# A change to a kernel

A Trainium2 kernel in raw Bass. Each change is traced through the code before it is run; then its result is given, and at the end why.

## The inputs

From the reference program:

~~~python
kernel_name = 'mk_flamingo_gated_d2_seqx_r4_518ec2'
~~~

The reference program's inputs, by name, type and shape:

~~~text
x: float32 [16, 256, 256]
ctx_1024: float32 [16, 120, 256]
mask_BxS2_bk0: bool [16, 120]
g_xattn: float32 [2]
g_ffn: float32 [2]
L0_xattn_rms_scale: float32 [256]
L0_xattn_q_w: float32 [4, 256, 64]
L0_xattn_kv_w: float32 [2, 1, 256, 64]
L0_xattn_out_w: float32 [4, 64, 256]
L0_ffn_w_gate: float32 [704, 256]
L0_ffn_w_up: float32 [704, 256]
L0_ffn_w_down: float32 [256, 704]
L1_xattn_Wq: float32 [256, 256]
L1_xattn_bq: float32 [256]
L1_xattn_Wk: float32 [256, 256]
L1_xattn_bk: float32 [256]
L1_xattn_Wv: float32 [256, 256]
L1_xattn_bv: float32 [256]
L1_xattn_Wo: float32 [256, 256]
L1_xattn_bo: float32 [256]
L1_ffn_Wr: float32 [256, 8]
L1_ffn_br: float32 [8]
L1_ffn_W1: float32 [8, 256, 1024]
L1_ffn_b1: float32 [8, 1024]
L1_ffn_W2: float32 [8, 256, 1024]
L1_ffn_b2: float32 [8, 1024]
L1_ffn_W3: float32 [8, 1024, 256]
L1_ffn_b3: float32 [8, 256]
~~~

## The kernel

This version passes the check below. Parts that the changes do not touch are left out, as marked.

~~~python
import numpy as np
import concourse.bass as bass
from concourse import mybir
from contextlib import ExitStack
NB, T, D = 16, 256, 256
P = 128
NT, NK = T // P, D // P
S = 120
H0, K0 = 4, 64
H1, K1 = 16, 16
PITCH = 32
FF0 = 704
NF0 = -(-FF0 // P)
HALF0 = FF0 // 2
BLK = 16
# ... lines 16 to 25 left out
C_ID, C_TRI, C_CQ, C_SQ = 0, 128, 256, 512
C_CK, C_SK, C_IOTA, C_BASE, C_PID = 768, 888, 1008, 1016, 1024
C_G = 1032
C_N = C_G + 48
def shape_constants():
# ... lines 31 to 33 left out
    half = K0 // 2
# ... lines 35 to 47 left out
def gated_stack(nc, x, ctx, mask, g_x, g_f, rms_scale, q_w, kv_w, out_w, w_gate, w_up, w_down,
# ... lines 49 to 57 left out
    with es:
# ... lines 59 to 72 left out
        C = sb("C", [P, C_N])
# ... lines 74 to 103 left out
        wo1 = sb("wo1", [P, 2, NK, D], f16)
# ... lines 105 to 109 left out
        bo_h = sb("bo_h", [1, 2, D], f16)
# ... lines 111 to 113 left out
        ct = sb("ct", [S, 2, D])
# ... lines 115 to 119 left out
        a_z = sb("a_z", [P, NT, D])
# ... lines 121 to 134 left out
        a_c = a_pt[:, 0, 0:2].rearrange("s h q -> s (h q)")
        a_rd = sb("a_rd", [P, NT, H0])
        a_o, a_ot = a_z, a_zt
        x2 = sb("x2", [P, 2, NT, D])
        f_st = sb("f_st", [P, 2, 8])
        f_rv = sb("f_rv", [P, 2])
        f_rs = sb("f_rs", [P, 2])
        f_z = sb("f_z", [P, NT, D])
        f_qs = sb("f_qs", [P, 3, NT * D // BLK])
        f_sg = sb("f_sg", [P, 2, HALF0])
        f_h = share(1, NT, FF0)
        f_hs = sb("f_hs", [P, NT, 3, FF0 // BLK])
        f_hm = share(1, NT, FF0)
        f_m = f_hm[:, 0, 0:NT * D]
        f_xt = f_hm[:, 1, 0:NK * T].bitcast(f16).rearrange("p (h k t) -> p h k t", h=2, k=NK)
        f_ht = sb("f_ht", [P, 2, NF0, T], f16)
        x3 = sb("x3", [P, 2, NT, D])
        zeros = x3[:, 1]
        cb = sb("cb", [S, 2, D])
# ... lines 154 to 156 left out
        b_z = sb("b_z", [P, NT, D])
        b_zt = sb("b_zt", [P, 2, NK, T], f16)
        b_ct = sb("b_ct", [P, 2, NK, S], f16)
# ... lines 160 to 167 left out
        b_o, b_ot = b_z, b_zt
# ... lines 169 to 214 left out
        bank = [es.enter_context(nc.psum_tensor(f"bank{i}", [P, 512], f32)) for i in range(8)]
# ... lines 216 to 228 left out
        A = Signals()
        (A.x_in0, A.x_in1, A.chain, A.stats, A.rsqrt, A.z, A.c, A.pen, A.zt, A.ct, A.zt_hi, A.zt_lo, A.ct_hi,
         A.ct_lo, A.q_mm, A.kv_mm, A.q, A.k, A.v, A.s_mm, A.mx, A.rd, A.sub, A.exp, A.pt_mm, A.pt, A.pv_mm,
         A.o, A.ot_mm, A.ot_hi, A.ot, A.out_mm, A.done) = (
            sem(f"a_{n}") for n in (
                "x_in0 x_in1 chain stats rsqrt z c pen zt ct zt_hi zt_lo ct_hi ct_lo q_mm kv_mm q k v s_mm mx "
                "rd sub exp pt_mm pt pv_mm o ot_mm ot_hi ot out_mm done").split())
        B = Signals()
        (B.c_in0, B.c_in1, B.chain, B.stats, B.rsqrt, B.z, B.zt, B.ct, B.zt_hi, B.zt_lo, B.ct_hi, B.ct_lo,
         B.q_mm, B.k_mm, B.q, B.k, B.v_mm, B.v, B.s_mm, B.mx, B.rd, B.sub, B.exp, B.pt_mm, B.pt, B.pv_mm, B.o,
         B.ot_mm, B.ot_hi, B.ot, B.out_mm, B.done, B.acc_out0, B.acc_out1) = (
            sem(f"b_{n}") for n in (
                "c_in0 c_in1 chain stats rsqrt z zt ct zt_hi zt_lo ct_hi ct_lo q_mm k_mm q k v_mm v s_mm mx rd "
                "sub exp pt_mm pt pv_mm o ot_mm ot_hi ot out_mm done acc_out0 acc_out1").split())
        F = Signals()
        (F.chain, F.stats, F.rsqrt, F.z, F.v, F.m, F.t, F.xt, F.xt_hi, F.xt_lo, F.gu_mm, F.silu, F.h, F.hq,
         F.hq_mm, F.hq_hi, F.hq_lo, F.d_mm, F.done, F.pool) = (
            sem(f"f_{n}") for n in (
                "chain stats rsqrt z v m t xt xt_hi xt_lo gu_mm silu h hq hq_mm hq_hi hq_lo d_mm done pool").split())
        R = Signals()
        (R.chain, R.stats, R.rsqrt, R.z, R.zt_mm, R.zt, R.hi, R.row_ok, R.out0, R.out1, R.free, R.lg_mm,
         R.diff, R.e, R.oneh, R.rank_mm, R.pair, R.done, R.sc0, R.sc1, R.pair_free, R.rank) = (
            sem(f"r_{n}") for n in (
                "chain stats rsqrt z zt_mm zt hi row_ok out0 out1 free lg_mm diff e oneh rank_mm pair done sc0 "
                "sc1 pair_free rank").split())
        W = Signals()
        (W.in_, W.split, W.out) = (
            sem(f"w_{n}") for n in (
                "in_ split out").split())
        M = Signals()
        (M.empty, M.zeros, M.table, M.ids0, M.x_in, M.xt_mm, M.xt, M.ab_mm, M.silu, M.h, M.hi, M.lo, M.y_mm,
         M.y, M.yw, M.scat, M.w0, M.w1, M.cur, M.copied, M.all_in, M.dve_ts, M.expert) = (
            sem(f"m_{n}") for n in (
                "empty zeros table ids0 x_in xt_mm xt ab_mm silu h hi lo y_mm y yw scat w0 w1 cur copied "
                "all_in dve_ts expert").split())
        class Chain:
            def __init__(self, eng, s, per):
                self.eng, self.s, self.per, self.n = eng, s, per, 0
# ... lines 267 to 272 stand in the diff
                ins.then_inc(self.s, 1)
            def wait(self, n=None):
                self.eng.wait_ge(self.s, self.base + (self.n if n is None else n))
            def hold(self):
                held(self.eng, self.s, self.base + self.n)
        def blocks(ap):
            return ap.rearrange("p (n k) -> p n k", k=BLK)
# ... lines 280 to 300 stand in the diff
            if before and FIRST_LOOP in before:
                before[FIRST_LOOP]()
            with eng.Fori(0, (END_LOOP - FIRST_LOOP) // 2) as i:
                for j in range(2):
                    step(stages, i * 2 + (FIRST_LOOP + j), (FIRST_LOOP + j) % 2, False)
            for s in range(END_LOOP, STEPS):
                step(stages, s, s % 2, True)
        def tok_rows(t, b):
            return t[bass.ds(b * T, T)].rearrange("(t p) d -> p t d", p=P)
        def load_a(sp, b, p):
            s_in = (A.x_in0, A.x_in1)[p]
            sp.dma_start(xin[:, p], x[b].rearrange("(t q) d -> q t d", q=P)).then_inc(s_in, 16)
            sp.dma_start(ct[:, p], ctx[b]).then_inc(s_in, 16)
# ... lines 314 to 328 left out
        def _(sp):
            sp.dma_start(C[:, :], consts).then_inc(consts_in, 16)
# ... lines 331 to 363 left out
            def load(s, odd):
                if isinstance(s, int) and not 1 <= s + 1 < NB + 2:
                    return
                if not isinstance(s, int) or (s >= 1 and s + 1 < NB):
                    sp.wait_ge(A.done, s)
                    load_a(sp, s + 1, (odd + 1) % 2)
                if not isinstance(s, int) or s >= 1:
                    if not isinstance(s, int) or s >= 3:
                        sp.wait_ge(B.done, s - 2)
                    p = (odd + 1) % 2
                    sp.dma_start(cb[:, p], ctx[s - 1]).then_inc((B.c_in0, B.c_in1)[p], 16)
            def weights(b, p):
                if not isinstance(b, int) or b >= 1:
                    sp.wait_ge(W.split, b * 6)
                    sp.dma_start(w_dst(b - 1), w_hl[:, :, :, :].rearrange("p c h n -> p (c h n)")).then_inc(W.out, 16)
                for j in range(3):
                    c = 3 * p + j
                    dst = w_st[:, j] if c < 4 else w_st[:, j].rearrange("p (j n) -> p j n", n=D)
                    sp.dma_start(dst, w_src(c, b, p)).then_inc(W.in_, 16)
            def x_out(b, p):
                sp.wait_ge(B.done, b + 1)
                sp.dma_start(tok_rows(acc, b), x3[:, p]).then_inc((B.acc_out0, B.acc_out1)[p], 16)
# ... lines 386 to 391 left out
            steps(sp, {"load": load, "W": weights, "B.out": x_out, "R.rank": rows_out})
            sp.wait_ge(W.split, 6 * NB)
            sp.dma_start(w_dst(NB - 1), w_hl[:, :, :, :].rearrange("p c h n -> p (c h n)")).then_inc(W.out, 16)
            sp.wait_ge(wB_done, 1)
            sp.wait_ge(b12_done, 1)
            sp.wait_ge(W.out, 16 * NB)
# ... lines 398 to 412 left out
        def _(pool):
            pool.sem_inc(M.expert, 2)
            pool.sem_inc(R.free, 2)
            pool.sem_inc(R.done, 1)
# ... lines 417 to 420 left out
            def pow_(G, rv, rs, n):
                def stage(b, p):
# ... lines 423 to 430 stand in the diff
                pool.tensor_tensor(v, v, m, ALU.subtract).then_inc(F.pool, 1)
                pool.wait_ge(F.pool, b * 3 + n + 1)
                pool.tensor_tensor(blocks(v), blocks(v), over(scale, BLK), ALU.mult).then_inc(F.hq, 1)
            def f_ht(t):
                def stage(b, p):
                    dequantise(b, 1 + t, f_h[:, t], f_hm[:, t], f_hs[:, t, 0])
                return stage
            def weights(b, p):
                pool.wait_ge(W.in_, b * 48 + 48)
                if not isinstance(b, int) or b >= 1:
                    pool.wait_ge(W.out, b * 16)
                pool.sem_inc(ticks, 1)
                for j in range(3):
                    if j:
                        held(pool, W.split, b * 6 + 2 * j)
                    pool.tensor_scalar(w_hl[:, j, 0], w_st[:, j], 1.0, 1.0, ALU.mult, ALU.mult).then_inc(W.split, 1)
                    pool.wait_ge(W.split, b * 6 + 2 * j + 1)
                    pool.tensor_tensor(w_hl[:, j, 1], w_st[:, j], w_hl[:, j, 0], ALU.subtract).then_inc(W.split, 1)
            def scatter(b, p):
# ... lines 450 to 455 left out
                            out=slots, out_offset=bass.IndirectOffsetOnAxis(ap=r_at[:, p, c, t:t + 1], axis=0),
                            in_=r_pair[:, p, c, t], in_offset=None).then_inc((R.sc0, R.sc1)[p], 16)
# ... lines 458 to 464 stand in the diff
            pool.wait_ge(W.out, 16 * NB)
            for s in (R.out0, R.out1, B.acc_out0, B.acc_out1):
# ... lines 467 to 497 left out
        def _(act):
            act.wait_ge(consts_in, 80)
            act.activation(gate[:, :], g_raw[:, :], ACT.Tanh).then_inc(gates_done, 1)
            def split_hi(G, src, hi, ready, done):
                def stage(b):
                    held(act, ready, b + 1)
                    act.activation(hi, src, ACT.Copy).then_inc(done, 1)
                return stage
            def a_t(b, p):
                held(act, A.zt, b + 1)
                act.activation(a_zt[:, 0].rearrange("p k t -> p (k t)"), bank[0][:, :], ACT.Copy).then_inc(A.zt_hi, 1)
                held(act, A.ct, b + 1)
                act.activation(a_ct[:, 0].rearrange("p k t -> p (k t)"), bank[1][:, 0:NK * S], ACT.Copy).then_inc(A.ct_hi, 1)
            def rounds(G, n, ex, sx, pt, tb):
                def make(k):
                    def stage(b, p):
                        if 1 <= k <= n:
                            held(act, G.pt_mm, b * n + k)
                            act.activation(pt[:, (k - 1) % 2].rearrange("s h q -> s (h q)"), tb[0:S, :], ACT.Copy).then_inc(G.pt, 1)
                        if k < n:
                            held(act, G.sub, b * n + k + 1)
                            act.activation(ex[:, k % 2], sx[:, k % 2], ACT.Exp).then_inc(G.exp, 1)
                    return stage
# ... lines 521 to 523 left out
            def out_t(G, ot, bk):
                def stage(b, p):
                    held(act, G.ot_mm, b + 1)
                    act.activation(ot[:, 0].rearrange("p k t -> p (k t)"), bk[:, :], ACT.Copy).then_inc(G.ot_hi, 1)
                return stage
            def f_t(b, p):
                held(act, F.xt, b + 1)
                act.activation(f_xt[:, 0].rearrange("p k t -> p (k t)"), bank[6][:, :], ACT.Copy).then_inc(F.xt_hi, 1)
            def f_gu(n):
                def stage(b, p):
                    held(act, F.gu_mm, b * 4 + n + 1)
                    act.activation(f_sg[:, n % 2], bank[6][:, 0:HALF0], ACT.Silu).then_inc(F.silu, 1)
                return stage
            def f_ht_(t):
                def stage(b, p):
                    held(act, F.hq_mm, b * 2 + t + 1)
                    c = slice(t * P, (t + 1) * P)
                    act.activation(f_ht[:, 0, 0:4, c], bank[6][:, :].rearrange("p (c q) -> p c q", c=4), ACT.Copy)
# ... lines 542 to 558 stand in the diff
                    last = act.activation(b_q[:, c], src, ACT.Identity, bias=bqk[:, c:c + 1])
                last.then_inc(B.q, 1)
            def r_t(b, p):
# ... lines 562 to 565 left out
                act.activation(r_zt[:, :, :].rearrange("p k t -> p (k t)"), bank[5][:, :], ACT.Copy).then_inc(R.zt, 1)
            def r_logit(b, p):
                held(act, R.diff, b + 1)
                act.activation(r_e[:, :], r_d[:, :], ACT.Exp).then_inc(R.e, 1)
            def prep_f():
                for n in range(7):
# ... lines 572 to 576 left out
                    else:
                        c = 2 * (n - 4)
                        rows_ = P if n < 6 else FF0 - 5 * P
# ... lines 580 to 586 stand in the diff
            steps(act, stages, {1: prep_f})
            act.wait_ge(b12_t, 1)
            act.activation(b12[:, :, :, :].rearrange("p a e c -> p (a e c)"), bank[0][:, 0:P], ACT.Copy).then_inc(b12_done, 1)
# ... lines 590 to 614 left out
        def _(dve):
# ... lines 616 to 620 left out
            def split(src, hi, lo):
                link(dve.tensor_copy(hi, src))
                link(dve.tensor_tensor(lo, src, hi, ALU.subtract))
# ... lines 624 to 629 left out
            link(dve.tensor_copy(tri[:, :], C[:, C_TRI:C_TRI + P]))
            link(dve.tensor_copy(ident_h[:, :], ident))
            link(dve.tensor_copy(r_cnt[:, :], C[:, C_BASE:C_BASE + NE]))
            link(dve.tensor_copy(r_tok[:, :], C[:, C_PID:C_PID + NT]))
# ... lines 634 to 638 left out
            split(st_q[:, :, :, :], wqa[:, 0], wqa[:, 1])
            hk = K0 // 2
            for k in range(NK):
                for d in range(2):
                    split(st_kv[:, 0, k], wka[:, 0, k, d], wka[:, 1, k, d])
                split(st_kv[:, 1, k], wv0[:, 0, k], wv0[:, 1, k])
            for i in range(2):
                for k in range(NK):
                    for half in range(2):
                        to, of = slice(half * hk, (half + 1) * hk), slice((1 - half) * hk, (2 - half) * hk)
# ... lines 649 to 652 left out
            split(st_o[:, :, :], wo0[:, 0], wo0[:, 1])
            dve.sem_inc(wA_done, 1)
            def quantise_prep(src, w):
                nb = w // BLK
                v, m = src, qt_w[:, 0:w]
# ... lines 658 to 668 left out
            def prep_f():
# ... lines 670 to 676 left out
                for n_ in range(7):
                    dve.wait_ge(wF_hi, n_ + 1)
                    if n_ < 4:
                        w, k = (wg, wu)[n_ // 2], n_ % 2
                        link(dve.tensor_tensor(w[:, 1, k, 0:512], bank[6][:, :], w[:, 0, k, 0:512], ALU.subtract))
                        link(dve.tensor_tensor(w[:, 1, k, 512:FF0], bank[7][:, 0:FF0 - 512], w[:, 0, k, 512:FF0], ALU.subtract))
                    else:
                        c = 2 * (n_ - 4)
                        r_ = P if n_ < 6 else FF0 - 5 * P
# ... lines 686 to 688 left out
            def prep_b():
# ... lines 690 to 696 left out
                for i, w in enumerate((wq1, wk1)):
                    for k in range(NK):
                        split(st1[:, i, k].rearrange("p (h d) -> p h d", d=K1), w[:, 0, k, :, 0:K1], w[:, 1, k, :, 0:K1])
                split(st1[:, 2], wv1[:, 0], wv1[:, 1])
                split(st1[:, 3], wo1[:, 0], wo1[:, 1])
                split(bo_f[:, :], bo_h[:, 0], bo_h[:, 1])
                split(bk_f[:, :, :].rearrange("o h d -> o (h d)"), bk_h[:, 0], bk_h[:, 1])
                dve.sem_inc(wB_done, 1)
            ca = Chain(dve, A.chain, 12)
            cf = Chain(dve, F.chain, 16)
            cb_ = Chain(dve, B.chain, 4)
            cr = Chain(dve, R.chain, 20)
# ... lines 709 to 724 left out
            def a_ln(b, p):
                ca.start(b)
                dve.wait_ge((A.x_in0, A.x_in1)[p], (b - p) * 24 + 48)
                for t in range(NT):
                    ca.link(dve.bn_stats(a_st[:, t, 0:6], xin[:, p, t]))
                ca.link(dve.bn_stats(a_st[0:S, 2, 0:6], ct[:, p]))
                ca.hold()
                for t in range(NT):
                    ca.link(dve.bn_aggr(a_st[:, t, 6:8], a_st[:, t, 0:6]))
                ca.link(dve.bn_aggr(a_st[0:S, 2, 6:8], a_st[0:S, 2, 0:6]))
                ca.wait()
                ca.link(dve.tensor_scalar(a_rv[:, 0:NT], a_st[:, 0:NT, 7], 1.0 + 1e-6, 1e-11, ALU.mult, ALU.add))
                ca.link(dve.scalar_tensor_tensor(a_rv[0:S, 2:3], a_st[0:S, 2, 6:7], a_st[0:S, 2, 6:7], a_st[0:S, 2, 7:8],
                                                 ALU.mult, ALU.add))
                ca.wait()
# ... lines 740 to 742 left out
                for t in range(NT):
                    last = dve.tensor_scalar(a_z[:, t], xin[:, p, t], a_st[:, t, 6:7], a_rs[:, t:t + 1], ALU.subtract, ALU.mult)
                last.then_inc(A.z, 1)
                dve.tensor_scalar(a_c, ct[:, p], a_rs[0:S, 2:3], None, ALU.mult).then_inc(A.c, 1)
            def low(lo, bk, hi, ready, done, v):
                dve.wait_ge(ready, v)
                dve.tensor_tensor(lo, bk, hi, ALU.subtract).then_inc(done, 1)
            def flat(ap):
                return ap.rearrange("p k t -> p (k t)")
            def a_t(b, p):
# ... lines 753 to 758 stand in the diff
                ca.link(dve.tensor_tensor(a_t1[:, :, :], bank[0][:, :].rearrange("p (c t) -> p c t", c=2), table(C_CQ, T, 2), ALU.mult))
                ca.link(dve.tensor_tensor(a_t2[:, :, :], bank[2][:, :].rearrange("p (c t) -> p c t", c=2), table(C_SQ, T, 2), ALU.mult))
                dve.wait_ge(A.kv_mm, b + 1)
                ca.link(dve.tensor_tensor(a_k1[:, :], bank[1][:, 0:S], C[:, C_CK:C_CK + S], ALU.mult))
                ca.link(dve.tensor_tensor(a_k2[:, :], bank[1][:, S:2 * S], C[:, C_SK:C_SK + S], ALU.mult))
                dve.tensor_copy(a_v[:, 0:K0], bank[1][0:S, 2 * S:2 * S + K0]).then_inc(A.v, 1)
                ca.wait(ca.n - 2)
                dve.tensor_tensor(a_q[:, :, :], a_t1[:, :, :], a_t2[:, :, :], ALU.add).then_inc(A.q, 1)
                ca.wait()
# ... lines 768 to 771 left out
            def rounds(G, n, sbk, pbk, mx, sx, rd, o, heads, width):
                def make(k):
                    def stage(b, p):
                        if k < n:
                            dve.wait_ge(G.s_mm, b * n + k + 1)
                            s4 = sbk[:, 0:QUAD * S].rearrange("p (h s) -> p h s", h=QUAD)
                            dve.tensor_reduce(mx[:, k % 2], s4, AX.X, ALU.max).then_inc(G.mx, 1)
                            dve.wait_ge(G.mx, b * n + k + 1)
                            dve.tensor_tensor(sx[:, k % 2], s4, over(mx[:, k % 2], S), ALU.subtract).then_inc(G.sub, 1)
                        r = k - 2
                        per = n // NT
                        if r >= 0 and r % per == per - 1:
                            t = r // per
                            dve.wait_ge(G.pv_mm, b * NT + t + 1)
                            pv = pbk[:, 0:heads * (width + 1)].rearrange("p (h d) -> p h d", h=heads)
                            dve.reciprocal(rd[:, t], pv[:, :, width]).then_inc(G.rd, 1)
                            dve.wait_ge(G.rd, b * NT + t + 1)
                            dve.tensor_tensor(o[:, t].rearrange("p (h d) -> p h d", h=heads), pv[:, :, 0:width],
                                              over(rd[:, t], width), ALU.mult).then_inc(G.o, 1)
                    return stage
                return make
            ra = rounds(A, RA, bank[0], bank[2], a_mx, a_sx, a_rd, a_o, H0, K0)
            rb = rounds(B, RB, bank[3], bank[5], b_mx, b_sx, b_rd, b_o, H1, K1)
            def out_t(G, ot, bk):
                def stage(b, p):
                    low(flat(ot[:, 1]), bk[:, :], flat(ot[:, 0]), G.ot_hi, G.ot, b + 1)
                return stage
            def add_out(G, x_new, x_old, bk):
                def stage(b, p):
                    dve.wait_ge(G.out_mm, b + 1)
                    if G is B:
                        dve.wait_ge(M.zeros, 32)
# ... lines 804 to 819 stand in the diff
                dve.scalar_tensor_tensor(v, v, BELOW, m, ALU.mult, ALU.add).then_inc(F.t, 1)
            def f_ln(b, p):
# ... lines 822 to 829 stand in the diff
                def stage(b, p):
                    t, half = divmod(n_, 2)
# ... lines 832 to 840 stand in the diff
                    held(dve, F.hq_hi, b * 2 + t + 1)
                    c = slice(t * P, (t + 1) * P)
                    r_ = FF0 - 5 * P
                    dve.tensor_tensor(f_ht[:, 1, 0:4, c], bank[6][:, :].rearrange("p (c q) -> p c q", c=4), f_ht[:, 0, 0:4, c], ALU.subtract)
                    dve.tensor_tensor(f_ht[:, 1, 4, c], bank[7][:, 0:P], f_ht[:, 0, 4, c], ALU.subtract)
                    dve.tensor_tensor(f_ht[0:r_, 1, 5, c], bank[7][0:r_, P:2 * P], f_ht[0:r_, 0, 5, c], ALU.subtract).then_inc(F.hq_lo, 1)
                return stage
            def f_d(b, p):
                dve.wait_ge(F.d_mm, b + 1)
                dve.tensor_tensor(x2[:, p], x1[:, p], bank[6][:, :].rearrange("p (t d) -> p t d", t=NT), ALU.add).then_inc(F.done, 1)
            def b_ln(b, p):
# ... lines 852 to 859 stand in the diff
                dve.tensor_tensor(b_v[:, :, 0:K1], bank[4][0:S, 0:D].rearrange("s (h d) -> s h d", h=H1),
                                  bvb[:, :].rearrange("s (h d) -> s h d", h=H1), ALU.add).then_inc(B.v, 1)
            def r_ln(b, p):
                cr.start(b)
                dve.wait_ge(B.done, b + 1)
                normalise(R, cr, b, x3[:, p], r_z, r_st, r_rv, r_rs, 1.0, 1e-5)
            def r_t(b, p):
# ... lines 867 to 872 stand in the diff
                for t in range(NT):
                    cr.link(dve.max(r_top[:, t], r_lg[:, t]))
                cr.wait()
                dve.tensor_tensor(r_d[:, :], r_top[:, :, 1], r_top[:, :, 0], ALU.subtract).then_inc(R.diff, 1)
                for t in range(NT):
                    cr.link(dve.max_index(r_idx[:, t], r_top[:, t], r_lg[:, t]))
                cr.wait()
                cr.link(dve.tensor_copy(r_if[:, :, :], r_idx[:, :, :]))
                cr.wait()
                iota = C[:, C_IOTA:C_IOTA + NE].unsqueeze(1).to_broadcast([P, NT, NE])
                for c in range(2):
                    cr.link(dve.tensor_tensor(r_m[:, c], iota, over(r_if[:, :, c], NE), ALU.is_equal))
# ... lines 885 to 890 stand in the diff
                cr.wait()
                cr.link(dve.tensor_tensor(r_cnt[:, :], bank[5][:, NT * NE:(NT + 1) * NE], r_cnt[:, :], ALU.add))
                for c in range(2):
                    last = dve.tensor_tensor(r_pick[:, c], r_m[:, c], r_sl[:, :, :], ALU.mult)
                cr.link(last)
                cr.wait()
                cr.link(dve.tensor_reduce(r_slot[:, :, :], r_pick[:, :, :, :], AX.X, ALU.add))
                dve.wait_ge(R.e, b + 1)
                cr.link(dve.tensor_scalar(r_w[:, 0], r_e[:, :], 1.0, None, ALU.add))
                cr.wait()
                cr.link(dve.reciprocal(r_w[:, 0], r_w[:, 0]))
                cr.wait()
# ... lines 903 to 905 left out
                cr.link(dve.tensor_tensor(r_w[:, 1], r_w[:, 0], r_e[:, :], ALU.mult))
                for c in range(2):
                    dve.tensor_copy(r_pair[:, p, c, :, 0], r_tok[:, :])
                cr.wait()
                dve.tensor_scalar(pw[:, 1, :, 1], r_w[:, 1], gate[:, 3:4], None, ALU.mult)
                cr.link(dve.tensor_copy(r_at[:, p], r_slot[:, :, :]))
                cr.wait()
                dve.tensor_scalar(r_tok[:, :], r_tok[:, :], float(T), None, ALU.add).then_inc(R.pair, 1)
# ... lines 914 to 925 stand in the diff
            link(dve.tensor_scalar(m_tmp[:, 1, 0:NE], m_tmp[:, 0, 0:NE], TILE - 1.0, 1.0 / TILE, ALU.add, ALU.mult))
            link(dve.tensor_scalar(m_tmp[:, 1, 0:NE], m_tmp[:, 1, 0:NE], 0.5 - 0.5 / TILE, 12582912.0, ALU.subtract, ALU.add))
# ... lines 928 to 931 left out
            g_ = C[0:1, C_G:C_G + 48]
            dve.wait_ge(W.out, 16 * NB)
# ... lines 934 to 970 left out
        def _(pe):
            def three(o, lh, rh, ll, rl, start, stop):
# ... lines 973 to 996 stand in the diff
                for w, bk in ((wqa, bank[0]), (wqb, bank[2])):
                    for c in range(2):
# ... lines 999 to 1010 left out
            def rounds(G, n, sbk, tbk, pbk, q, kk, v, ex, pt, heads, width, v_ready):
                per = n // NT
                rows_h = PITCH if G is B else K0
                side = P // rows_h
                def make(k):
                    def stage(b, p):
                        if k < n:
                            t, h0 = k // per, (k % per) * QUAD
                            if k == 0:
                                pe.wait_ge(G.q, b + 1)
                                pe.wait_ge(G.k, b + 1)
                                if G is A:
                                    pe.wait_ge(A.pen, b + 1)
                            else:
                                pe.wait_ge(G.sub, b * n + k)
                            if G is A:
                                pe.matmul(sbk[:, 0:QUAD * S], ones_bf[0:1, :], a_pen[:, :].unsqueeze(1).to_broadcast([1, QUAD, S]),
                                          start=True, stop=False)
                            for c in range(h0 // side, (h0 + QUAD) // side):
                                at = (c * side - h0) * S
                                kc = kk[:, c] if G is B else kk
                                last = pe.matmul(sbk[:, at:at + side * S], q[:, c, t * P:(t + 1) * P], kc[:, :, :] if G is A else kc,
                                                 start=G is B, stop=G is B or at > 0)
                            last.then_inc(G.s_mm, 1)
                        if 1 <= k <= n:
                            pe.wait_ge(G.exp, b * n + k)
                            if k >= 2:
                                pe.wait_ge(G.pt, b * n + k - 1)
                            elif k == 1:
                                pe.wait_ge(v_ready, b + 1)
                            for j in range(QUAD):
                                last = pe.transpose(tbk[0:S, j * P:(j + 1) * P], ex[:, (k - 1) % 2, j], ident)
                            last.then_inc(G.pt_mm, 1)
                        if k >= 2:
                            r = k - 2
                            t, h0 = r // per, (r % per) * QUAD
                            pe.wait_ge(G.pt, b * n + r + 1)
                            if t >= 1 and r % per == 0:
                                pe.wait_ge(G.o, b * NT + t)
                            for j in range(QUAD):
                                h = h0 + j
                                va = v[:, h] if G is B else v[:, :]
                                last = pe.matmul(pbk[:, h * (width + 1):(h + 1) * (width + 1)], pt[:, r % 2, j], va, start=True, stop=True)
                            if r % per == per - 1:
                                last.then_inc(G.pv_mm, 1)
                    return stage
# ... lines 1057 to 1059 left out
            def out_t(G, o, bk):
                def stage(b, p):
                    pe.wait_ge(G.o, b * NT + NT)
                    for k in range(NK):
                        for t in range(NT):
                            last = pe.transpose(bk[:, k * T + t * P:k * T + (t + 1) * P], o[:, t, k * P:(k + 1) * P], ident)
                    last.then_inc(G.ot_mm, 1)
                return stage
            def out_mm(G, ot, w, bk, bias):
                def stage(b, p):
                    pe.wait_ge(G.ot, b + 1)
                    for t in range(NT):
                        o, c = bk[:, t * D:(t + 1) * D], slice(t * P, (t + 1) * P)
                        if bias is not None:
                            pe.matmul(o, ones_h[:, :], bias[:, 0], start=True, stop=False)
                            pe.matmul(o, ones_h[:, :], bias[:, 1], start=False, stop=False)
                        for k in range(NK):
                            last = three(o, ot[:, 0, k, c], w[:, 0, k], ot[:, 1, k, c], w[:, 1, k],
                                         k == 0 and bias is None, k == NK - 1)
                    last.then_inc(G.out_mm, 1)
                return stage
            def f_t(b, p):
                pe.wait_ge(F.hq, b * 3 + 1)
                pe.wait_ge(wF_done, 7)
                for k in range(NK):
                    for t in range(NT):
                        last = pe.transpose(bank[6][:, k * T + t * P:k * T + (t + 1) * P], f_z[:, t, k * P:(k + 1) * P], ident)
                last.then_inc(F.xt, 1)
            def f_gu(n):
                def stage(b, p):
                    t, half = divmod(n, 2)
                    if n == 0:
                        pe.wait_ge(F.xt_lo, b + 1)
                    else:
                        pe.wait_ge(F.h, b * 4 + n)
                    c, f = slice(t * P, (t + 1) * P), slice(half * HALF0, (half + 1) * HALF0)
                    for w, bk in ((wg, bank[6]), (wu, bank[7])):
                        for k in range(NK):
                            last = three(bk[:, 0:HALF0], f_xt[:, 0, k, c], w[:, 0, k, f], f_xt[:, 1, k, c], w[:, 1, k, f], k == 0, k == NK - 1)
                    last.then_inc(F.gu_mm, 1)
                return stage
            def f_ht_(t):
                def stage(b, p):
                    pe.wait_ge(F.hq, b * 3 + t + 2)
                    if t:
                        pe.wait_ge(F.hq_lo, b * 2 + t)
                    else:
                        pe.wait_ge(F.h, b * 4 + 4)
                    for c in range(NF0):
                        w = min(P, FF0 - c * P)
                        bk = bank[6] if c < 4 else bank[7]
                        last = pe.transpose(bk[0:w, (c % 4) * P:(c % 4 + 1) * P], f_h[:, t, c * P:c * P + w], ident)
                    last.then_inc(F.hq_mm, 1)
                return stage
            def f_d(b, p):
                pe.wait_ge(F.hq_lo, b * 2 + 2)
                for t in range(NT):
                    q = slice(t * P, (t + 1) * P)
                    for c in range(NF0):
                        w = min(P, FF0 - c * P)
# ... lines 1120 to 1126 stand in the diff
                    for i in range(2):
                        pe.matmul(bank[4][:, c * S:(c + 1) * S], bk_h[:, i, c * P:(c + 1) * P], ones_h[:, 0:S], start=i == 0, stop=False)
                    for k in range(NK):
# ... lines 1130 to 1135 stand in the diff
                    o = bank[3 + 2 * (c // 2)][:, (c % 2) * T:(c % 2 + 1) * T]
                    for k in range(NK):
                        wh, wl = (wq1[:, i, k, 4 * c:4 * c + 4].rearrange("p h d -> p (h d)") for i in range(2))
                        last = three(o, wh, b_zt[:, 0, k], wl, b_zt[:, 1, k], k == 0, k == NK - 1)
                last.then_inc(B.q_mm, 1)
            def b_v_(b, p):
# ... lines 1142 to 1145 left out
            def r_t(b, p):
# ... lines 1147 to 1151 left out
            def r_logit(b, p):
                pe.wait_ge(R.zt, b + 1)
# ... lines 1154 to 1167 left out
            def prep_f():
                for n in range(7):
# ... lines 1170 to 1172 left out
                    if n < 4:
                        st, k = (st_g, st_u)[n // 2], n % 2
                        for c in range(NF0):
                            w = min(P, FF0 - c * P)
                            bk = bank[6] if c < 4 else bank[7]
                            last = pe.transpose(bk[:, (c % 4) * P:(c % 4) * P + w], st[0:w, c, k * P:(k + 1) * P], C[0:w, C_ID:C_ID + w])
# ... lines 1179 to 1182 left out
                            for k in range(NK):
                                last = pe.transpose(bank[6][0:w, j * D + k * P:j * D + (k + 1) * P], st_d[:, k, c * P:c * P + w], ident)
# ... lines 1185 to 1191 stand in the diff
            stages.update({f"F.gu{k}": f_gu(k) for k in range(4)})
            steps(pe, stages, {1: prep_f})
# ... lines 1194 to 1240 left out
def kernel(**inputs):
# ... lines 1242 to 1253 left out
    for name, a in zip(("consts", "empty"), shape_constants()):
# ... lines 1255 to 1259 left out
~~~

## The check

Each version is built for the chip and then run in the instruction-level simulator with its race detector on. The run must end, and the outputs must be finite and agree with the reference within bounds. A version can fail by a data race, a semaphore race, a deadlock, NaN or inf, wrong values, a read of memory that it has not written, or a refusal by the build. The simulator fills memory that was never written with NaN and refuses most reads of bytes that still belong to an earlier tile. The race detector takes semaphore waits and drains, with what follows from them, as order. Queue order serves between TensorE's matmuls and transposes, except in the row-tile case below; on another engine it does not order a compute instruction's write after an earlier compute instruction's read, whatever the distance. It also counts as data races, when nothing orders them, two engines on one PSUM bank and 32-partition quadrant, reads included; two matmuls from different row tiles of one tiling mode into one bank and quadrant; and two Pool instructions in which different Q7 cores both read or both write the same 16 partitions, the cores being counted from each operand's start partition. A wait on an engine's compute instruction covers its earlier compute instructions. Most reads of SBUF or PSUM bytes last written under another tensor's name are refused, padding included.

## Change 1, to the kernel above

~~~diff
--- before.py
+++ after.py
@@ -267,6 +267,8 @@
             def start(self, b):
                 assert self.n in (0, self.per), self.n
                 self.base, self.n = b * self.per, 0
+            def go_on(self, b):
+                self.base = b * self.per
             def link(self, ins):
                 self.n += 1
                 assert self.n <= self.per, "chain"
@@ -280,21 +282,20 @@
         def over(ap, n):
             return ap.unsqueeze(2).to_broadcast([ap.shape[0], ap.shape[1], n])
         RA, RB = NT, NT * (H1 // QUAD)
-        ORDER = ["load", "R.ln", "A.ln", "F.ln", "B.ln", "R.t", "A.t", "F.t", "R.logit", "B.t", "A.qkv", "R.rank",
-                 "F.gu0", "B.qk", "A.r0", "F.gu1", "B.v", "A.r1", "F.gu2", "B.r0", "A.r2", "F.gu3", "B.r1", "A.r3",
-                 "W", "B.r2", "F.ht0", "B.r3", "A.ot", "F.ht1", "B.r4", "A.out", "B.r5", "F.d", "B.r6", "B.r7", "B.r8",
-                 "B.r9", "B.ot", "B.out"]
-        LAG = {"A": 0, "F": 1, "W": 1, "B": 2, "R": 3}
+        ORDER = ("load R.ln B.ct F.ln A.r0 B.k F.lnq R.t A.r1 B.v B.ln R.logit A.r2 F.t B.zt R.rank F.gu0 B.q "
+                 "F.gu1 F.gu2 F.q0a F.gu3 B.r0 F.q0b A.r3 F.q0c B.r1 F.q1a A.r4 F.q1b B.r2 F.q1c A.r5 B.r3 A.ot W "
+                 "F.ht0 B.r4 A.out A.ln F.ht1 B.r5 A.t F.d B.r6 A.qkv B.r7 B.r8 B.r9 B.ot B.out").split()
+        LAG = {"A": 0, "F": 1, "W": 1, "B": 2, "R": 3, "A.ln": -1, "A.t": -1, "A.qkv": -1}
         FIRST_LOOP, END_LOOP, STEPS = 3, 15, NB + 3
         def step(stages, s, odd, static):
             for name in ORDER:
-                lag = LAG.get(name[0], 0)
+                lag = LAG.get(name, LAG.get(name[0], 0))
                 if static and name != "load" and not 0 <= s - lag < NB:
                     continue
                 if name in stages:
                     stages[name](s - lag, (odd - lag) % 2)
         def steps(eng, stages, before=None):
-            for s in range(FIRST_LOOP):
+            for s in range(-1, FIRST_LOOP):
                 if before and s in before:
                     before[s]()
                 step(stages, s, s % 2, True)
@@ -423,8 +424,7 @@
                     pool.wait_ge(G.stats, b + 1)
                     pool.tensor_tensor(rs[:, 0:n], rv[:, 0:n], mhalf[:, 0:n], ALU.pow).then_inc(G.rsqrt, 1)
                 return stage
-            def f_ln(b, p):
-                pow_(F, f_rv, f_rs, 2)(b, p)
+            def f_lnq(b, p):
                 dequantise(b, 0, f_z[:, :, :].rearrange("p t d -> p (t d)"), f_m, f_qs[:, 0])
             def dequantise(b, n, v, m, scale):
                 pool.wait_ge(F.t, b * 3 + n + 1)
@@ -458,7 +458,7 @@
                 pool.wait_ge((R.sc0, R.sc1)[p], (b - p) * 32 + 64)
                 pool.sem_inc(R.pair_free, 1)
             steps(pool, {"A.ln": pow_(A, a_rv, a_rs, 3), "B.ln": pow_(B, b_rv, b_rs, 2), "R.ln": pow_(R, r_rv, r_rs, 2),
-                         "F.ln": f_ln, "F.ht0": f_ht(0), "F.ht1": f_ht(1), "W": weights, "R.rank": scatter})
+                         "F.ln": pow_(F, f_rv, f_rs, 2), "F.lnq": f_lnq, "F.ht0": f_ht(0), "F.ht1": f_ht(1), "W": weights, "R.rank": scatter})
             pool.wait_ge(R.sc0, 64 * NB // 2)
             pool.wait_ge(R.sc1, 64 * NB // 2)
             pool.wait_ge(M.zeros, 32)
@@ -542,17 +542,19 @@
                     act.activation(f_ht[:, 0, 4, c], bank[7][:, 0:P], ACT.Copy)
                     act.activation(f_ht[0:FF0 - 5 * P, 0, 5, c], bank[7][0:FF0 - 5 * P, P:2 * P], ACT.Copy).then_inc(F.hq_hi, 1)
                 return stage
-            def b_t(b, p):
+            def b_zt_(b, p):
                 held(act, B.zt, b + 1)
                 act.activation(b_zt[:, 0].rearrange("p k t -> p (k t)"), bank[3][:, :], ACT.Copy).then_inc(B.zt_hi, 1)
+            def b_ct_(b, p):
                 held(act, B.ct, b + 1)
                 act.activation(b_ct[:, 0].rearrange("p k t -> p (k t)"), bank[4][:, 0:NK * S], ACT.Copy).then_inc(B.ct_hi, 1)
-            def b_qk(b, p):
+            def b_k_(b, p):
                 held(act, B.k_mm, b + 1)
                 for j in range(QUAD):
                     h = slice(PITCH * j, PITCH * (j + 1))
                     last = act.activation(b_k[h, :, j], bank[4][h, 0:QUAD * S].rearrange("p (c s) -> p c s", c=QUAD), ACT.Copy)
                 last.then_inc(B.k, 1)
+            def b_q_(b, p):
                 held(act, B.q_mm, b + 1)
                 for c in range(QUAD):
                     src = bank[3 + 2 * (c // 2)][:, (c % 2) * T:(c % 2 + 1) * T]
@@ -580,7 +582,7 @@
                         act.activation(wd[:, 0, c], bank[6][:, 0:D], ACT.Copy)
                         act.activation(wd[0:rows_, 0, c + 1], bank[6][0:rows_, D:2 * D], ACT.Copy).then_inc(wF_hi, 1)
             stages = {"A.t": a_t, "A.ot": out_t(A, a_ot, bank[0]), "F.t": f_t, "F.ht0": f_ht_(0), "F.ht1": f_ht_(1),
-                      "B.t": b_t, "B.qk": b_qk, "B.ot": out_t(B, b_ot, bank[3]), "R.t": r_t, "R.logit": r_logit}
+                      "B.zt": b_zt_, "B.ct": b_ct_, "B.k": b_k_, "B.q": b_q_, "B.ot": out_t(B, b_ot, bank[3]), "R.t": r_t, "R.logit": r_logit}
             stages.update({f"A.r{k}": ra(k) for k in range(RA + 2)})
             stages.update({f"B.r{k}": rb(k) for k in range(RB + 2)})
             stages.update({f"F.gu{n}": f_gu(n) for n in range(4)})
@@ -753,6 +755,7 @@
                 low(flat(a_zt[:, 1]), bank[0][:, :], flat(a_zt[:, 0]), A.zt_hi, A.zt_lo, b + 1)
                 low(flat(a_ct[:, 1]), bank[1][:, 0:NK * S], flat(a_ct[:, 0]), A.ct_hi, A.ct_lo, b + 1)
             def a_qkv(b, p):
+                ca.go_on(b)
                 def table(at, n, reps):
                     return C[:, at:at + n].unsqueeze(1).to_broadcast([P, reps, n])
                 dve.wait_ge(A.q_mm, b + 1)
@@ -804,16 +807,18 @@
                         held(dve, R.free, b + 1)
                     dve.tensor_tensor(x_new[:, p], x_old[:, p], bk[:, :].rearrange("p (t d) -> p t d", t=NT), ALU.add).then_inc(G.done, 1)
                 return stage
-            def quantise(v, m, sc, b, n):
+            def quantise_a(v, m, sc, b, n):
                 cf.link(dve.tensor_reduce(sc[:, 2], blocks(v), AX.X, ALU.max, apply_absolute_value=True))
                 cf.wait()
                 cf.link(dve.tensor_scalar(sc[:, 0], sc[:, 2], SIXTH, 1e-12, ALU.mult, ALU.max))
                 cf.wait()
                 dve.reciprocal(sc[:, 1], sc[:, 0]).then_inc(F.v, 1)
+            def quantise_b(v, m, sc, b, n):
                 dve.wait_ge(F.v, b * 3 + n + 1)
                 cf.link(dve.tensor_tensor(blocks(v), blocks(v), over(sc[:, 1], BLK), ALU.mult))
                 cf.wait()
                 cf.link(dve.tensor_scalar(m.bitcast(i32), v.bitcast(i32), 0x7F800000, None, ALU.bitwise_and))
+            def quantise_c(v, m, sc, b, n):
                 cf.wait()
                 dve.tensor_scalar(m, m, 1.0, ROUND, ALU.max, ALU.mult).then_inc(F.m, 1)
                 dve.wait_ge(F.m, b * 3 + n + 1)
@@ -822,8 +827,18 @@
                 cf.start(b)
                 dve.wait_ge(A.done, b + 1)
                 normalise(F, cf, b, x1[:, p], f_z, f_st, f_rv, f_rs, 1.0, 1e-5)
+            def f_lnq(b, p):
+                cf.go_on(b)
                 dve.wait_ge(F.z, b + 1)
-                quantise(f_z[:, :, :].rearrange("p t d -> p (t d)"), f_m, f_qs, b, 0)
+                for part in (quantise_a, quantise_b, quantise_c):
+                    part(f_z[:, :, :].rearrange("p t d -> p (t d)"), f_m, f_qs, b, 0)
+            def f_q(t, part):
+                def stage(b, p):
+                    cf.go_on(b)
+                    if part is quantise_a:
+                        dve.wait_ge(F.h, b * 4 + 2 * t + 2)
+                    part(f_h[:, t], f_hm[:, t], f_hs[:, t], b, 1 + t)
+                return stage
             def f_t(b, p):
                 low(flat(f_xt[:, 1]), bank[6][:, :], flat(f_xt[:, 0]), F.xt_hi, F.xt_lo, b + 1)
             def f_gu(n_):
@@ -832,9 +847,6 @@
                     dve.wait_ge(F.silu, b * 4 + n_ + 1)
                     dve.tensor_tensor(f_h[:, t, half * HALF0:(half + 1) * HALF0], f_sg[:, n_ % 2], bank[7][:, 0:HALF0],
                                       ALU.mult).then_inc(F.h, 1)
-                    if half == 1:
-                        dve.wait_ge(F.h, b * 4 + n_ + 1)
-                        quantise(f_h[:, t], f_hm[:, t], f_hs[:, t], b, 1 + t)
                 return stage
             def f_ht_(t):
                 def stage(b, p):
@@ -852,8 +864,9 @@
                 cb_.start(b)
                 dve.wait_ge(F.done, b + 1)
                 normalise(B, cb_, b, x2[:, p], b_z, b_st, b_rv, b_rs, 1.0, 1e-5)
-            def b_t(b, p):
+            def b_zt_(b, p):
                 low(flat(b_zt[:, 1]), bank[3][:, :], flat(b_zt[:, 0]), B.zt_hi, B.zt_lo, b + 1)
+            def b_ct_(b, p):
                 low(flat(b_ct[:, 1]), bank[4][:, 0:NK * S], flat(b_ct[:, 0]), B.ct_hi, B.ct_lo, b + 1)
             def b_v_(b, p):
                 dve.wait_ge(B.v_mm, b + 1)
@@ -867,6 +880,7 @@
                 dve.wait_ge(R.hi, b + 1)
                 dve.tensor_tensor(r_row[:, :, 1], r_z[:, :, :], r_row[:, :, 0], ALU.subtract).then_inc(R.row_ok, 1)
             def r_logit(b, p):
+                cr.go_on(b)
                 dve.wait_ge(R.lg_mm, b + 1)
                 cr.link(dve.tensor_copy(r_lg[:, :, :], bank[5][:, 0:NT * NE].rearrange("p (t e) -> p t e", t=NT)))
                 cr.hold()
@@ -885,6 +899,7 @@
                 cr.wait()
                 dve.tensor_tensor(r_mb[:, :, :], r_m[:, 0], r_m[:, 1], ALU.add).then_inc(R.oneh, 1)
             def r_rank(b, p):
+                cr.go_on(b)
                 dve.wait_ge(R.rank_mm, b + 1)
                 ranks = bank[5][:, 0:NT * NE].rearrange("p (t e) -> p t e", t=NT)
                 cr.link(dve.tensor_tensor(r_sl[:, :, :], ranks, r_cnt[:, :].unsqueeze(1).to_broadcast([P, NT, NE]), ALU.add))
@@ -914,12 +929,14 @@
                 dve.wait_ge(R.pair, b + 1)
                 dve.sem_inc(R.done, 1)
             stages = {"A.ln": a_ln, "A.t": a_t, "A.qkv": a_qkv, "A.ot": out_t(A, a_ot, bank[0]), "A.out": add_out(A, x1, xin, bank[1]),
-                      "F.ln": f_ln, "F.t": f_t, "F.ht0": f_ht_(0), "F.ht1": f_ht_(1), "F.d": f_d,
-                      "B.ln": b_ln, "B.t": b_t, "B.v": b_v_, "B.ot": out_t(B, b_ot, bank[3]), "B.out": add_out(B, x3, x2, bank[4]),
+                      "F.ln": f_ln, "F.lnq": f_lnq, "F.t": f_t, "F.ht0": f_ht_(0), "F.ht1": f_ht_(1), "F.d": f_d,
+                      "B.ln": b_ln, "B.zt": b_zt_, "B.ct": b_ct_, "B.v": b_v_, "B.ot": out_t(B, b_ot, bank[3]), "B.out": add_out(B, x3, x2, bank[4]),
                       "R.ln": r_ln, "R.t": r_t, "R.logit": r_logit, "R.rank": r_rank}
             stages.update({f"A.r{k}": ra(k) for k in range(RA + 2)})
             stages.update({f"B.r{k}": rb(k) for k in range(RB + 2)})
             stages.update({f"F.gu{k}": f_gu(k) for k in range(4)})
+            stages.update({f"F.q{t}{x}": f_q(t, part) for t in range(NT)
+                           for x, part in zip("abc", (quantise_a, quantise_b, quantise_c))})
             steps(dve, stages, {1: prep_f, 2: prep_b})
             cnt = r_cnt[:, :]
             link(dve.tensor_tensor(m_tmp[:, 0, 0:NE], cnt, C[:, C_BASE:C_BASE + NE], ALU.subtract))
@@ -973,24 +990,25 @@
                 pe.matmul(o, lh, rh, start=start, stop=False)
                 pe.matmul(o, ll, rh, start=False, stop=False)
                 return pe.matmul(o, lh, rl, start=False, stop=stop)
-            def transposes(G, z, c, c_part, bz, bc, z_ready, c_ready):
+            def z_t(G, z, bz, z_ready):
                 def stage(b, p):
                     pe.wait_ge(z_ready, b + 1)
                     for k in range(NK):
                         for t in range(NT):
                             last = pe.transpose(bz[:, k * T + t * P:k * T + (t + 1) * P], z[:, t, k * P:(k + 1) * P], ident)
                     last.then_inc(G.zt, 1)
-                    src = c(p)
-                    if c_part is None:
-                        pe.wait_ge(c_ready, b + 1)
-                    else:
-                        pe.wait_ge(c_part[p], (b - p) * 8 + 16)
-                    for k in range(NK):
-                        last = pe.transpose(bc[:, k * S:(k + 1) * S], src[:, k * P:(k + 1) * P], C[0:S, C_ID:C_ID + S])
-                    last.then_inc(G.ct, 1)
-                return stage
-            a_t = transposes(A, a_z, lambda p: a_c, None, bank[0], bank[1], A.z, A.c)
-            b_t = transposes(B, b_z, lambda p: cb[:, p], (B.c_in0, B.c_in1), bank[3], bank[4], B.z, None)
+                return stage
+            def c_t(G, src, bc):
+                for k in range(NK):
+                    last = pe.transpose(bc[:, k * S:(k + 1) * S], src[:, k * P:(k + 1) * P], C[0:S, C_ID:C_ID + S])
+                last.then_inc(G.ct, 1)
+            def a_t(b, p):
+                z_t(A, a_z, bank[0], A.z)(b, p)
+                pe.wait_ge(A.c, b + 1)
+                c_t(A, a_c, bank[1])
+            def b_ct_(b, p):
+                pe.wait_ge((B.c_in0, B.c_in1)[p], (b - p) * 8 + 16)
+                c_t(B, cb[:, p], bank[4])
             def a_qkv(b, p):
                 pe.wait_ge(A.zt_lo, b + 1)
                 pe.wait_ge(wA_done, 1)
@@ -1120,7 +1138,7 @@
                         last = three(bank[6][:, t * D:(t + 1) * D], f_ht[0:w, 0, c, q], wd[0:w, 0, c], f_ht[0:w, 1, c, q], wd[0:w, 1, c],
                                      c == 0, c == NF0 - 1)
                 last.then_inc(F.d_mm, 1)
-            def b_qk(b, p):
+            def b_k_(b, p):
                 pe.wait_ge(wB_done, 1)
                 pe.wait_ge(B.ct_lo, b + 1)
                 for c in range(QUAD):
@@ -1130,6 +1148,7 @@
                         wh, wl = (wk1[:, i, k, 4 * c:4 * c + 4].rearrange("p h d -> p (h d)") for i in range(2))
                         last = three(bank[4][:, c * S:(c + 1) * S], wh, b_ct[:, 0, k], wl, b_ct[:, 1, k], False, k == NK - 1)
                 last.then_inc(B.k_mm, 1)
+            def b_q_(b, p):
                 pe.wait_ge(B.zt_lo, b + 1)
                 pe.wait_ge(R.done, b + 1)
                 for c in range(QUAD):
@@ -1185,7 +1204,7 @@
                     last.then_inc(wF_t, 1)
             stages = {"A.t": a_t, "A.qkv": a_qkv, "A.ot": out_t(A, a_o, bank[0]), "A.out": out_mm(A, a_ot, wo0, bank[1], None),
                       "F.t": f_t, "F.ht0": f_ht_(0), "F.ht1": f_ht_(1), "F.d": f_d,
-                      "B.t": b_t, "B.qk": b_qk, "B.v": b_v_, "B.ot": out_t(B, b_o, bank[3]), "B.out": out_mm(B, b_ot, wo1, bank[4], bo_h),
+                      "B.zt": z_t(B, b_z, bank[3], B.z), "B.ct": b_ct_, "B.k": b_k_, "B.q": b_q_, "B.v": b_v_, "B.ot": out_t(B, b_o, bank[3]), "B.out": out_mm(B, b_ot, wo1, bank[4], bo_h),
                       "R.t": r_t, "R.logit": r_logit, "R.rank": r_rank}
             stages.update({f"A.r{k}": ra(k) for k in range(RA + 2)})
             stages.update({f"B.r{k}": rb(k) for k in range(RB + 2)})
~~~

### Trace

1. The diff, hunk by hunk.
 - `Chain.go_on`: resets `base` only.
 - `ORDER`, `LAG`, `steps`: A.ln, A.t and A.qkv get lag -1. Static steps start at -1. B.t is split into B.ct and B.zt, B.qk into B.k and B.q, and quantising into F.lnq and F.q0a to F.q1c.
 - Pool: `f_ln` is split into the pow and `f_lnq` (F.t, F.hq, F.pool).
 - ACT: `b_t` and `b_qk` are split (banks 3, 4, 5; B.zt_hi, B.ct_hi, B.k, B.q), and the dictionary follows.
 - DVE: `ca.go_on`; `quantise` in three parts (f_hm, f_hs, F.v, F.m, F.t); `f_lnq`, `f_q`; the F.h wait leaves `f_gu`; `b_t` is split; `cr.go_on`; the stages.
 - PE: `transposes` becomes `z_t` and `c_t`, with new `a_t` and `b_ct_` (banks 0, 1, 3, 4); `b_qk` is split; the stages.

2. Chain counts. Does `cf` still make 16 links per batch? `quantise_a` makes two and `quantise_b` two, so three quantisations make 12; the `normalise` body is left out, and the total is unchanged by the split. Their order on DVE is F.ln, F.lnq, q0a, q0b, q0c, q1a, q1b, q1c, all with one b per step. A.ln and A.qkv both have lag -1, so `ca` too stays within one step. `go_on` sets `b * self.per`, which equals what `start(b)` set. This closes.

3. Step range. At s=-1, A.ln has b=0 and p=(1+1)%2=0; every lag-0 stage has b=-1 and is skipped, and `load(-1)` returns because `1 <= 0` is false. In the loop s=3..14 gives A.ln b=4..15. At s=15, b=16 is skipped by `0 <= s - lag < NB`. RA=2, so A.r4 and A.r5 are in no dictionary and are skipped. A.ln(s+1) reads xin that `load` fetched at step s after `wait_ge(A.done, s)`; the earlier user of that parity is batch s-1, whose add is done by then. The first loads are in omitted lines.

4. Does moving A.ln ahead break the aliases a_o = a_z, a_ot = a_zt, a_c in a_pt? DVE runs A.out(s) first, which waits `G.out_mm`; that covers PE's transposes of a_o and its reads of a_pt and a_ot. ACT's write of a_zt waits A.zt, produced by PE after its out_mm. PE's z transposes into bank 0 wait A.z and its c transposes into bank 1 wait A.c, both signalled by DVE after its A.out read of bank 1. Closed by `pe.wait_ge(A.c, b + 1)`.

5. F split. q0a waits `F.h >= b*4+2` before reading f_h[:, 0], and q1a waits b*4+4. q1b writes f_hm[:, 1], where f_xt lives; F.h at b*4+4 follows F.silu, hence F.gu_mm of gu3, so PE has finished reading f_xt. gu3 now issues between q0a and q0b and writes f_h[:, 1], while q0 touches f_h[:, 0]. PE's gu3 waits F.h b*4+3, given by gu2. F.v, F.m and F.t keep the order 0, 1, 2 and Pool keeps lnq, ht0, ht1, so the counts b*3+n+1 hold.

6. Could the new order deadlock? Every engine follows the same ORDER, so a cycle needs a stage waiting on a later one. B.q waits `R.done`, which R.rank gives earlier in the step. B.k waits B.ct_lo from B.ct. Pool's A.ln comes after W and F.ht0; W needs SP's W, which stands after load and R.rank, and F.ht0 needs q0c's F.t. No printed wait points forward.

7. B stream, bank 3. B.zt on PE waits B.z, which DVE gives in B.ln after its last reads of bank 3 in B.ot. Bank 5 in B.q is behind R.done. These close.

8. B stream, bank 4. The old `transposes` stage did `pe.wait_ge(z_ready, b + 1)` before the c part. Through B.z (DVE's B.ln) that wait placed PE after DVE's earlier B.out. The new `b_ct_` has only `pe.wait_ge((B.c_in0, B.c_in1)[p], (b - p) * 8 + 16)`, then transposes into `bank[4]`. What orders that after the previous batch's read of bank 4?
 - The last user is B.out: PE `out_mm(B, b_ot, wo1, bank[4], bo_h)` raises B.out_mm; DVE's `add_out(B, x3, x2, bank[4])` waits it, reads the whole of bank 4 and raises B.done.
 - B.out ends the ORDER. The next step begins load, R.ln, B.ct. PE's dictionary holds neither load nor R.ln, so PE's next instructions after B.out are the c_in wait and the transposes.

9. Could c_in carry the order? SP loads cb for batch s-1 at step s, after `B.done >= s-2` when s >= 3. For B.ct at s=3, b=1, p=1: the wait is c_in1 >= (1-1)*8+16 = 16. That load was issued at s=2, where the B.done wait is skipped. The read to be protected is B.out(b=0), at the end of s=2; nothing in the load depends on it. For s=4, b=2: c_in0 >= 32, from a load at s=3 that waited B.done >= 1, which is B.out(0); the read at risk is B.out(1), needing B.done >= 2. For s=10, b=8: the load at s=9 waited B.done >= 7, while B.out(7) needs 8. It is always one batch short.

10. Could another PE wait carry it? Between `last.then_inc(G.out_mm, 1)` and the B.ct transposes there is only the c_in wait. Earlier PE waits, such as B.ot for B.out, precede DVE's B.out read. A Fori back edge could at most help at the loop boundary, not between j=0 and j=1, nor from s=2 into s=3. The order is absent.

11. The overlap is real: the c transposes write bank 4 columns 0 to 239 on 128 partitions, while DVE reads all 512 columns on 128 partitions. The Trainium skill's PSUM page says that two engines on one bank and quadrant at once collide whatever the columns, and that software must order them. PE also reaches the transposes soon: its c_in value landed long before, while DVE has just been released by B.out_mm and in B.out also waits M.zeros and possibly `held(dve, R.free, ...)`.

12. Remaining B places: B.k's writes into bank 4 follow B.ct_lo, which DVE issues after its B.out, so only the c transposes are exposed. The b_ct write by ACT follows B.ct, and PE's earlier reads of b_ct precede that in order. B.v's wait lines are left out; its position after B.k is unchanged.

13. Weighing: chains, aliases, step range and stage order close. One fault stands, first met at s=3: PE transposes ctx for batch 1 into bank 4 with no order after DVE's B.out read of batch 0. It lacks an order on every schedule and the detector is on, so it should be reported as a PSUM data race before any value comparison.

Verdict before the run: it fails with a data race (chance of passing: 4 in 100).

### Result

The version failed with a data race.

~~~text
PsumBankConflict: PSUM bank conflict (core 0): DVE READ(bank4) and the earlier PE WRITE(bank4) both use PSUM bank 4, partitions 0-31, and nothing orders them: the earlier instruction is PE instruction #704 and engine DVE is only synchronized with PE instructions through #702.
Prior Instruction I-5243 :  PE Matmult out=[dt.float32@bank4_set+120:[[512, 128], [1, 120]]] in=[dt.float32@C_set:[[1080, 120], [1, 120]], dt.float32@cb_set+384:[[512, 120], [1, 128]]] start_tensor_calc=True stop_tensor_calc=True is_transpose=True tile_size=(128, 128) tile_position=(0, 0)  update:S[b_ct]++1
Current Instruction I-2697 : DVE TensorTensor out=[dt.float32@x3_set:[[1024, 128], [1, 512]]] in=[dt.float32@x2_set:[[1024, 128], [1, 512]], dt.float32@bank4_set:[[512, 128], [1, 512]]] op=AluOpType.add  update:S[b_done]++1
~~~

## Trying a fix

Step 8 found this fault, and steps 9 and 10 excluded a carrier. The message's `cb_set+384` and `bank4_set+120` are the second transpose of an odd batch in `b_ct_`; the DVE add raising `b_done` is `add_out(B, ...)`, synchronized with PE only through #702. PE must first wait `B.done >= b`.

~~~diff
--- before.py
+++ after.py
@@ -1008,4 +1008,6 @@
                 c_t(A, a_c, bank[1])
             def b_ct_(b, p):
+                if not isinstance(b, int) or b >= 1:
+                    pe.wait_ge(B.done, b)
                 pe.wait_ge((B.c_in0, B.c_in1)[p], (b - p) * 8 + 16)
                 c_t(B, cb[:, p], bank[4])
~~~

`B.done` reaches b when DVE has read bank 4 for batch b-1, so both transposes now follow that read. The guard skips batch 0. That B.out stands in the preceding step and its matmuls are already issued, so the wait adds no cycle on printed lines; the next increment depends on PE's later B.out_mm. The remaining risk is a fault in left-out waits, such as those of B.v or R.t, which the first message may have hidden. Chance of passing: 85 in 100.

The patched version passed the check.

The run confirms that the added order closes the reported conflict and that nothing else the check sees was left behind it; the patched version was not run on a chip. The patch cures the fault with the order that bank 4 needs. It gives up the overlap of PE's ctx transposes with DVE's preceding B.out, and because PE's queue is in order also that of the PE stages behind them, such as A.r0; the split and new ORDER remain. The printed code shows no other place to mend.

## Why change 1 failed

The deciding rule stands in the check and on the Trainium skill's PSUM page: two engines that use one bank and quadrant must be ordered, whatever the columns. Before the change, PE's wait on B.z in `transposes` ran ahead of both parts and so protected the ctx transposes too. A chip would be harmed: a collision error and bad reads if they overlap, or columns 0 to 239 overwritten before the add.

The trace in hindsight. One claim was false: step 12 said that only the c transposes are exposed. ACT's `b_ct_` also reads bank 4 behind B.ct alone, and B.out is not ahead of it on ACT, so that read too had no order after DVE's B.out read; the same added wait cures it through B.ct. Step 8 decided the case, and steps 9 and 10 hold as well.

Step 2 (`normalise`), step 3 (first loads) and step 12 (B.v's waits) rested on left-out lines. The patched version keeps the rest of the change, so the chain, range, alias and ordering doubts of steps 2 to 7 are settled for the simulator only. The trace named no second fault, and the run showed none.

To carry over. When a stage is split so that its second half runs earlier, list every wait of the old first half and ask which earlier accesses by other engines, reads or writes, to the memory that the second half uses it ordered, here the reads of a PSUM bank. A wait on the input load orders the input, and here its own guard on B.done lagged the bank's last reader by one batch.
